# A change to a kernel

A Trainium2 kernel in raw Bass. Each change is traced through the code before it is run; then its result is given, and at the end why.

## The inputs

From the reference program:

~~~python
kernel_name = 'mk_sandwich_d2_jaxref_r8_255d4e'
~~~

The reference program's inputs, by name, type and shape:

~~~text
L0_attn_hidden_states: float32 [2, 1024, 256]
L0_attn_slope_rate: float32 [16, 1, 1]
L0_attn_w_qkv: float32 [6144, 256]
L0_attn_w_gate: float32 [2048, 256]
L0_attn_w_out: float32 [256, 2048]
L0_attn_norm_w: float32 [2048]
L0_ffn_gate_w: float32 [16, 256]
L0_ffn_w_gate_up: float32 [16, 256, 352]
L0_ffn_w_down: float32 [16, 176, 256]
L0_ffn_shared_gate_up: float32 [256, 704]
L0_ffn_shared_down: float32 [352, 256]
L1_attn_Wq: float32 [256, 256]
L1_attn_bq: float32 [256]
L1_attn_Wk: float32 [256, 32]
L1_attn_bk: float32 [32]
L1_attn_Wv: float32 [256, 32]
L1_attn_bv: float32 [32]
L1_attn_Wo: float32 [256, 256]
L1_attn_bo: float32 [256]
L1_ffn_w_gate_up: float32 [2048, 256]
L1_ffn_w_down: float32 [256, 1024]
~~~

## The kernel

This version passes the check below. Parts that the changes do not touch are left out, as marked.

~~~python
import math
import numpy as np
import concourse.bass as bass
from concourse import mybir
from concourse.alu_op_type import AluOpType as ALU
from contextlib import ExitStack
F32 = mybir.dt.float32
F32R = mybir.dt.float32r
BF16 = mybir.dt.bfloat16
I32 = mybir.dt.int32
ACT = mybir.ActivationFunctionType
AX = mybir.AxisListType
# ... lines 13 to 18 left out
SEGS = TOK // SEG
# ... lines 20 to 62 left out
    def sem(self, name):
        self.sems.append(self.stack.enter_context(self.nc.semaphore(f"{self.name}_{name}")))
        return self.sems[-1]
class Chain:
    def __init__(self, eng, sem, base=0):
        self.eng, self.sem, self.base, self.n = eng, sem, base, 0
# ... lines 69 to 78 left out
        self.keep = keep
# ... lines 80 to 116 left out
class Norms:
    ROUNDS = SEGS + 2
    def __init__(self, c, keep, tag, y, banks, z_all=None, pool_from=SEGS + 1):
        self.pool_from, self.added, self.z_y_ready = pool_from, c.sem(f"{tag}_added"), c.sem(f"{tag}_z_y")
        self.keep, self.y, self.banks, self.z_all = keep, y, banks, z_all
# ... lines 122 to 126 left out
        self.spread_ready, self.root_ready, self.affine_ready, self.z_x_ready, self.turned, self.high, self.low = (
            c.sem(f"{tag}_{n}") for n in ("spread", "root", "affine", "z_x", "turned", "high", "low"))
# ... lines 129 to 135 left out
    def dve_round(self, dve, chain, r, y_wait=None, split=True):
# ... lines 137 to 190 left out
    def act_high(self, act, g):
        for k in range(KT):
            act.wait_ge(self.turned, KT * g + k + 1)
# ... lines 194 to 202 left out
    def pe_turn(self, pe, g):
        pe.wait_ge(self.z_x_ready, g + 1)
        for k in range(KT):
# ... lines 206 to 209 left out
            last.then_inc(self.turned, 1)
class AttentionOutput:
    def __init__(self, c, keep, y):
        self.keep, self.y = keep, y
        keep.more = c.sb("more", [P, 2048])
        keep.expert_down = c.row[0:IH, :].rearrange("p (e n f) -> p e n f", e=NE, n=2)
# ... lines 216 to 254 left out
def linear_attention(nc, keep, x, slope, w_pairs, wout_pairs, norm_w, output, after):
    with Scope(nc, "lin") as c:
# ... lines 257 to 268 left out
        bank = c.banks(8)
        sem = c.sem
# ... lines 271 to 275 left out
        heads_sb, own, norms_own, zeroed = sem("heads"), sem("own"), sem("norms_own"), sem("zeroed")
# ... lines 277 to 453 left out
        def dve_pass(dve, hp, first, last, chain, norms_chain=None):
# ... lines 455 to 518 left out
        STEPS_FIRST, STEPS = 1 + 4 + 6 * (SEGS - 1), 4 + 6 * SEGS
        with nc.Block() as block:
# ... lines 521 to 546 left out
            def _(dve):
                chain = Chain(dve, own)
# ... lines 549 to 559 left out
                with dve.Fori(1, PAIRS - 1) as hp:
                    chain = Chain(dve, own, (hp - 1) * STEPS + STEPS_FIRST)
                    dve_pass(dve, hp, False, False, chain)
                    assert chain.n == STEPS
                chain = Chain(dve, own, (PAIRS - 2) * STEPS + STEPS_FIRST)
# ... lines 565 to 589 left out
    keep.x = c.sb("x", [P, TT, HID])
    keep.xT_hi = c.sb("xT_hi", [P, KT, TOK], F32R)
    keep.xT_lo = c.sb("xT_lo", [P, KT, TOK], F32R)
    keep.ident = c.sb("ident", [P, P])
# ... lines 594 to 636 left out
    def __init__(self, c, keep, tag, y, z=None, added=None):
# ... lines 638 to 687 left out
class TurnNorm:
    def __init__(self, c, keep, tag, z):
        self.keep, self.banks, self.z = keep, None, z
        self.z_ready, self.turned, self.high, self.low = (c.sem(f"{tag}_{n}") for n in ("z", "turned", "high", "low"))
# ... lines 692 to 694 left out
    def act_apply(self, act, g):
        act.wait_ge(self.affine.ready, g + 1)
        if g:
            act.wait_ge(self.turned, KT * g)
        apply(act, self.z, self.keep.x[:, g * TPS:(g + 1) * TPS, :], self.affine).then_inc(self.z_ready, 1)
    def pe_turn(self, pe, g):
        pe.wait_ge(self.z_ready, g + 1)
        for k in range(KT):
# ... lines 703 to 706 left out
            last.then_inc(self.turned, 1)
    def act_high(self, act, g):
        for k in range(KT):
            act.wait_ge(self.turned, KT * g + k + 1)
# ... lines 711 to 741 left out
class Swiglu:
    def __init__(self, nc, c, keep, y, banks, widths, start=0, weights=None, place=None):
        self.start = start
        place = place or c
        self.nc, self.keep, self.y, self.bank, self.widths = nc, keep, y, banks, widths
# ... lines 747 to 777 left out
    def act_step(self, act, g, j):
        n, w = (g - self.start) * self.J + j, self.widths[j]
        b = n % 2
        _, wide = self.tokens(g)
        act.wait_ge(self.g_mm, n + 1)
        if n >= 2:
            act.wait_ge(self.h_sb, n - 1)
        act.activation(self.silu[0:w, b, wide], self.bank[b][0:w, wide], ACT.Silu).then_inc(self.silu_sb, 1)
    def act_output(self, act, g):
        act.wait_ge(self.down_mm, (g - self.start + 1) * self.J)
        first, count = self.parts[g]
        for t in range(first, first + count, 2):
            act.activation(self.y[:, t:t + 2, :].rearrange("p t f -> p (t f)"), self.bank[4 + t % TPS // 2][:], ACT.Copy).then_inc(self.y_sb, 1)
    def dve_step(self, dve, chain, g, j):
        n, w = (g - self.start) * self.J + j, self.widths[j]
        b = n % 2
        _, wide = self.tokens(g)
        h, h_hi, h_lo = (a[0:w, b, wide] for a in (self.h, self.h_hi, self.h_lo))
        dve.wait_ge(self.silu_sb, n + 1)
        dve.wait_ge(self.u_mm, n + 1)
        chain.link(dve.tensor_tensor(h, self.silu[0:w, b, wide], self.bank[2 + b][0:w, wide], ALU.mult))
        if n >= 2:
            dve.wait_ge(self.down_mm, n - 1)
        chain.link(dve.tensor_copy(h_hi, h))
        dve.tensor_tensor(h_lo, h, h_hi.bitcast(F32), ALU.subtract).then_inc(self.h_sb, 1)
    def dve_product(self, dve, g, j):
        n, w = (g - self.start) * self.J + j, self.widths[j]
        b = n % 2
        _, wide = self.tokens(g)
        dve.wait_ge(self.silu_sb, n + 1)
        dve.wait_ge(self.u_mm, n + 1)
        if n >= 2:
            dve.wait_ge(self.h_sb, n - 1)
        dve.tensor_tensor(self.h[0:w, b, wide], self.silu[0:w, b, wide], self.bank[2 + b][0:w, wide], ALU.mult).then_inc(self.product_sb, 1)
    def act_round(self, act, g, j):
        n, w = (g - self.start) * self.J + j, self.widths[j]
        b = n % 2
        _, wide = self.tokens(g)
        act.wait_ge(self.product_sb, n + 1)
        if n >= 2:
            act.wait_ge(self.down_mm, n - 1)
        act.activation(self.h_hi[0:w, b, wide], self.h[0:w, b, wide], ACT.Copy).then_inc(self.rounded, 1)
    def dve_rest(self, dve, g, j):
        n, w = (g - self.start) * self.J + j, self.widths[j]
        b = n % 2
        _, wide = self.tokens(g)
        h, h_hi, h_lo = (a[0:w, b, wide] for a in (self.h, self.h_hi, self.h_lo))
        dve.wait_ge(self.product_sb, n + 1)
        dve.wait_ge(self.rounded, n + 1)
        dve.tensor_tensor(h_lo, h, h_hi.bitcast(F32), ALU.subtract).then_inc(self.h_sb, 1)
    def pe_up(self, pe, g, j):
        n, w = (g - self.start) * self.J + j, self.widths[j]
        b = n % 2
        toks, wide = self.tokens(g)
        if g == self.start and not self.split_before:
            pe.wait_ge(self.up_lo, 2 * j + 2)
        if n >= 2:
            pe.wait_ge(self.h_sb, n - 1)
        for cols, to, sem in zip(self.columns(j), (self.bank[b], self.bank[2 + b]), (self.g_mm, self.u_mm)):
            for f in range(KT):
                last = three_passes(self.nc, to[0:w, wide], (self.w_hi[:, f, cols], self.w_lo[:, f, cols]),
                                    (self.keep.xT_hi[:, f, toks], self.keep.xT_lo[:, f, toks]), f == 0, f == KT - 1)
            last.then_inc(sem, 1)
    def pe_down(self, pe, g, j):
        n, w = (g - self.start) * self.J + j, self.widths[j]
        b = n % 2
        pe.wait_ge(self.h_sb, n + 1)
        if g == self.start and not self.split_before:
            pe.wait_ge(self.down_lo, j + 1)
        if g > self.start and j == 0:
            pe.wait_ge(self.y_sb, 2 * min(g - self.start, SEGS - 1 - self.start))
        first, count = self.parts[g]
        for t in range(count):
            to = self.bank[4 + (first + t) % TPS // 2][:, t % 2 * HID:(t % 2 + 1) * HID]
            toks = slice(t * P, (t + 1) * P)
            last = three_passes(self.nc, to, (self.h_hi[0:w, b, toks], self.h_lo[0:w, b, toks]), (self.d_hi[0:w, j, :], self.d_lo[0:w, j, :]),
                                j == 0 and t % 2 == 0, j == self.J - 1, skip=True)
        last.then_inc(self.down_mm, 1)
FFN = [P] * 8
LATE = 2
def feed_forward(nc, keep, y, before, turn, fetched, out):
    with Scope(nc, "ffn") as c:
        bank = c.banks(8)
        net = Swiglu(nc, c, keep, y, bank, FFN, weights=SwigluWeights(c, FFN, fetched))
        turn.banks = bank[6:8]
# ... lines 863 to 869 stand in the diff
            def _(sp):
                for g in range(SEGS + 1):
                    sp.wait_ge(after.added, g + 1)
                    first, count = net.parts[g]
                    at = slice(first, first + count)
                    sp.dma_start(out[:, at, :], keep.x[:, at, :]).then_inc(stored, DMA)
                sp.wait_ge(stored, (SEGS + 1) * DMA)
            @block.gpsimd
            def _(pool):
                chain = Chain(pool, pool_own)
                pool.memset(after.affine.power[:], -0.5).then_inc(after.affine.powered, 1)
                before.affine.scale_and_shift(pool, chain, 1)
                before.add(pool, 1)
                for g in range(SEGS):
                    if g + 1 < SEGS:
                        turn.affine.scale_and_shift(pool, chain, g + 1)
                    if g:
                        after.affine.scale_and_shift(pool, chain, g - 1)
                        after.add(pool, g - 1)
                    if g + 2 < SEGS:
                        before.affine.scale_and_shift(pool, chain, g + 2)
                        before.add(pool, g + 2)
                after.pool_scale_first(pool)
            @block.vector
            def _(dve):
                chain = Chain(dve, own)
                net.dve_low(dve, 0)
                for half in range(2):
                    before.statistics(dve, chain, 1, half)
                net.dve_low(dve, 1)
                for g in range(SEGS):
                    late = LATE if g == 0 else 0
                    for j in range(J):
                        if g == 0 and j + 2 < J:
                            net.dve_low(dve, j + 2)
                        net.dve_step(dve, chain, g, j)
# ... lines 906 to 915 left out
                for j in range(J):
                    net.dve_step(dve, chain, SEGS, j)
# ... lines 918 to 928 left out
            def _(act):
                net.act_high(act, 0)
                net.act_high(act, 1)
                for g in range(SEGS):
                    late = LATE if g == 0 else 0
                    for j in range(J):
                        if g == 0 and j + 2 < J:
                            net.act_high(act, j + 2)
                        net.act_step(act, g, j)
# ... lines 938 to 946 left out
                        if j == 1 and g:
                            net.act_output(act, g - 1)
                        if j == 7 and g + 2 < SEGS:
                            before.act_apply(act, g + 2)
                for j in range(J):
                    net.act_step(act, SEGS, j)
                    if j == 1:
                        net.act_output(act, LAST)
                net.act_output(act, SEGS)
                after.act_root_second(act)
            @block.tensor
            def _(pe):
                for g in range(SEGS):
                    pe.wait_ge(turn.low, KT * (g + 1))
                    for j in range(J):
                        net.pe_up(pe, g, j)
                        if j >= 2 or g:
                            n = g * J + j - 2
                            net.pe_down(pe, n // J, n % J)
                        if j == (3 + LATE if g == 0 else 3) and g + 1 < SEGS:
                            turn.pe_turn(pe, g + 1)
                for j in range(J):
                    net.pe_up(pe, SEGS, j)
                    n = SEGS * J + j - 2
                    net.pe_down(pe, n // J, n % J)
                for j in (J - 2, J - 1):
                    net.pe_down(pe, SEGS, j)
# ... lines 974 to 978 left out
class Router:
    def __init__(self, nc, c, keep, banks, place):
        self.nc, self.keep = nc, keep
# ... lines 982 to 1002 left out
        self.before, self.every = c.sb("before", [P, P], BF16), c.sb("every", [P, P], BF16)
# ... lines 1004 to 1029 left out
        made, upto, before = self.made, self.upto, self.before
# ... lines 1031 to 1062 left out
    def pe_tokens(self, pe, b):
        pe.wait_ge(self.row_hot_ready, b + 1)
        pe.wait_ge(self.token_hot_ready, b + 1)
        for t in range(TT):
            last = pe.matmul(self.tokens_bank[:, 0:2 * SLOT_TILES].rearrange("p (a s) -> p a s", a=2), self.row_hot[b][:, t // 2, :, t % 2],
                             self.token_hot[b][:, :, t // 2, :, t % 2], start=b == 0 and t == 0, stop=b == 1 and t == TT - 1, skip_group_check=True)
        last.then_inc(self.tokens_mm, 1)
# ... lines 1070 to 1133 left out
    def pe_ranks(self, pe):
        chosen, every, bank = self.chosen, self.every, self.ranks_bank
        pe.wait_ge(self.chosen_ready, 1)
        pe.wait_ge(self.made, 12)
        for t in range(TT):
            pe.matmul(bank[:, TT * NE:TT * NE + NE], every[:], chosen[:, t, :], start=t == 0, stop=t == TT - 1, skip_group_check=True)
        pe.matmul(bank[:, 0:TT * NE], self.before[:], chosen[:].rearrange("p t e -> p (t e)"), start=False, stop=False, skip_group_check=True)
        for t in range(TT - 1):
            later = TT - 1 - t
            last = pe.matmul(bank[:, (t + 1) * NE:TT * NE].rearrange("p (t e) -> p t e", e=NE), every[:],
                             chosen[:, t:t + 1, :].broadcast_to([P, later, NE]), start=False, stop=t == TT - 2, skip_group_check=True)
        last.then_inc(self.ranks, 1)
    def dve_slots(self, dve, chain):
        counts_over, tiles, tiles_to, base, rest, where_of, where = (
            self.counts_over, self.tiles, self.tiles_to, self.base, self.rest, self.where_of, self.where)
        dve.wait_ge(self.ranks, 1)
        per = lambda a: a.rearrange("p (e o) -> p e o", o=1).broadcast_to([P, NE, NE])
        along = lambda a: a.rearrange("p (o e) -> p o e", o=1).broadcast_to([P, NE, NE])
        chain.link(dve.tensor_copy(base[:], self.ranks_bank[:, TT * NE:TT * NE + NE]))
        chain.link(dve.tensor_tensor(counts_over[:], per(base[:]), along(self.thresholds[:]), ALU.is_gt))
        chain.link(dve.tensor_reduce(tiles[:], counts_over[:], AX.X, ALU.add))
        chain.link(dve.tensor_tensor(counts_over[:], self.upto[:], along(tiles[:]), ALU.mult))
        chain.link(dve.tensor_reduce(tiles_to[:], counts_over[:], AX.X, ALU.add))
        chain.link(dve.tensor_tensor(base[:], tiles_to[:], tiles[:], ALU.subtract))
        chain.link(dve.tensor_scalar(base[:], base[:], float(P), None, ALU.mult))
        chain.link(dve.tensor_tensor(rest[:], self.ranks_bank[:, 0:TT * NE].rearrange("p (t e) -> p t e", e=NE), self.over_t(base[:]), ALU.add))
        both = rest.rearrange("p (b t) e -> p b t e", b=1).broadcast_to([P, 2, TT, NE])
        slots = self.keep.slots[:]
        chain.link(dve.tensor_tensor(where_of, both, self.ones, ALU.mult))
        chain.link(dve.tensor_reduce(where[:], where_of, AX.X, ALU.add))
        chain.link(dve.tensor_copy(slots, where[:]))
        chain.step(dve.tensor_scalar(self.row_i[:], slots, P - 1, None, ALU.bitwise_and))
        chain.link(dve.tensor_scalar(self.tile_i[:], slots, P.bit_length() - 1, None, ALU.logical_shift_right))
        dve.tensor_copy(self.row_b[:], self.row_i[:]).then_inc(self.rows_ready, 1)
        dve.tensor_copy(self.tile_b[:], self.tile_i[:]).then_inc(self.rows_ready, 1)
    def dve_passed(self, dve, chain):
        ends = self.tiles_to[0:1, :].rearrange("p (o e) -> p o e", o=1).broadcast_to([1, SLOT_TILES, NE])
        numbers = self.tile_no[:].rearrange("p (i o) -> p i o", o=1).broadcast_to([1, SLOT_TILES, NE])
        dve.wait_ge(self.token_hot_ready, 2)
        chain.link(dve.tensor_tensor(self.passed[:], numbers, ends, ALU.is_ge))
    def dve_tiles(self, dve, chain):
        chain.link(dve.tensor_reduce(self.expert_f[:], self.passed[:], AX.X, ALU.add))
# ... lines 1176 to 1182 stand in the diff
    LOADS = 6
    def __init__(self, c, keep, net, banks, tokens_x, sorted_y):
        self.keep, self.bank, self.tokens_x, self.sorted_y = keep, banks, tokens_x, sorted_y
        self.up, self.down_w = keep.expert_up, keep.expert_down
        flat = lambda a: a[:].rearrange("p b t -> p (b t)")
        def tiles(place, start, count, width):
            return [place[:, start + b * width:start + (b + 1) * width] for b in range(count)]
        self.xs = [keep.spare[:, b, :] for b in range(self.X)]
        self.xT = [a.rearrange("p (k t) -> p k t", k=KT) for a in tiles(flat(net.silu), 0, 2, KT * P)]
        self.silu = tiles(flat(net.silu), 2 * KT * P, 2, INNER)
        self.hT = [a[0:IH, :].rearrange("p (i t) -> p i t", i=2) for a in tiles(flat(net.h), 0, 2, 2 * P)]
        self.h = tiles(flat(net.h), 4 * P, 2, INNER)
        self.ys = tiles(net.weights.loaded, 0, self.X, HID)
        self.xs_in, self.stored = keep.xs_in, [c.sem(f"stored{b}") for b in range(self.X)]
        self.down_in, self.x_turned, self.xT_sb, self.gu_mm, self.silu_sb, self.h_sb, self.h_turned, self.hT_sb, self.y_mm, self.ys_sb = (
            c.sem(n) for n in ("experts_down_in", "x_turned", "xT", "gu_mm", "silu_sb", "h_sb", "h_turned", "hT", "y_mm", "ys"))
    def sp_load(self, sp, w_down, first, end):
        sp.dma_start(self.down_w[:, first:end], w_down[first:end].rearrange("e i n f -> i e n f")).then_inc(self.down_in, DMA)
    def sp_store(self, sp):
        N, X = self.N, self.X
        for i in range(N):
            sp.wait_ge(self.ys_sb, i + 1)
            sp.dma_start(self.sorted_y[i * P:(i + 1) * P, :], self.ys[i % X]).then_inc(self.stored[i % X], DMA)
        for b in range(X):
            sp.wait_ge(self.stored[b], len(range(b, N, X)) * DMA)
    def pool_gather(self, pool):
        X = self.X
        for i in range(self.N):
            if i >= X:
                pool.wait_ge(self.x_turned, i - X + 1)
            pool.indirect_dma_start(out=self.xs[i % X], out_offset=None, in_=self.tokens_x,
                                    in_offset=bass.IndirectOffsetOnAxis(ap=self.keep.slot_token[:, i:i + 1], axis=0)).then_inc(self.xs_in[i % X], DMA)
    def pe(self, pe):
        N, X, keep, bank = self.N, self.X, self.keep, self.bank
# ... lines 1217 to 1270 left out
        N, bank = self.N, self.bank
# ... lines 1272 to 1283 left out
    def dve(self, dve):
        N, X, bank = self.N, self.X, self.bank
        for i in range(N + 2):
# ... lines 1287 to 1297 left out
            if i >= 2:
                n = i - 2
                dve.wait_ge(self.y_mm, n + 1)
                if n >= X:
                    dve.wait_ge(self.stored[n % X], n // X * DMA)
                dve.tensor_copy(self.ys[n % X], bank[6 + n % 2][:, 0:HID]).then_inc(self.ys_sb, 1)
def close_attention_and_route(nc, keep, y, output, norms, w_up, w_down, gate_w, tokens_x, expert_up):
    keep.route = y, output, norms, w_up, w_down, gate_w, expert_up
def experts(nc, keep, expert_down, tokens_x, sorted_y):
    y, output, norms, w_up, w_down, gate_w, expert_up = keep.route
    with Scope(nc, "route") as c:
        bank = c.banks(8)
        normed = norms.z_all
        keep.spare = norms.z_y[:]
        norms.banks = bank[6:8]
        net = Swiglu(nc, c, keep, y, bank, SHARED, weights=keep.shared)
        net.product_sb, net.rounded = c.sem("product"), c.sem("rounded")
        router = Router(nc, c, keep, (bank[4], bank[5], bank[6], bank[7]), net.weights.loaded)
        stored, own = c.sem("stored"), c.sem("own")
# ... lines 1317 to 1319 left out
        STEPS = [(g, j) for g in range(SHARED_EARLY) for j in range(J)]
        with nc.Block() as block:
            @block.sync
            def _(sp):
                router.load(sp, gate_w)
# ... lines 1325 to 1328 left out
                for g in range(SEGS):
                    sp.wait_ge(norms.z_x_ready, g + 1)
                    at = slice(g * TPS, (g + 1) * TPS)
                    sp.dma_start(tiles[:, at, :], normed[:, at, :]).then_inc(stored, DMA)
                sp.wait_ge(stored, SEGS * DMA)
                sp.wait_ge(norms.turned, KT * SEGS)
                work.sp_load(sp, expert_down, 0, 4)
                work.sp_load(sp, expert_down, 4, 8)
                sp.wait_ge(router.tokens_mm, 1)
                work.sp_load(sp, expert_down, 8, 10)
                work.sp_load(sp, expert_down, 12, 14)
                sp.wait_ge(work.xs_in[1], DMA)
                work.sp_load(sp, expert_down, 10, 12)
                work.sp_load(sp, expert_down, 14, 16)
                work.sp_store(sp)
            @block.gpsimd
            def _(pool):
                router.pool_constants(pool)
                pool.wait_ge(stored, SEGS * DMA)
                pool.wait_ge(router.slot_token_ready, 1)
                work.pool_gather(pool)
            @block.vector
            def _(dve):
                chain = Chain(dve, own)
                dve.memset(router.gate[:], 0.0).then_inc(router.zeroed, 1)
                output.dve_factor(dve, L, bank[0:2])
                router.dve_gate(dve)
                norms.dve_low(dve, 0)
                norms.dve_round(dve, chain, L, lambda half: dve.wait_ge(output.y_ready, 2 * L + half + 1), split=False)
                norms.dve_low(dve, 1)
                norms.dve_round(dve, chain, L + 1, split=False)
                norms.dve_low(dve, 2)
                net.dve_low(dve, 0)
                net.dve_low(dve, 1)
                norms.dve_low(dve, 3)
                net.dve_low(dve, 2)
                router.dve_shift(dve, chain)
                router.dve_scores(dve, chain)
                net.dve_product(dve, *STEPS[0])
                net.dve_product(dve, *STEPS[1])
                net.dve_rest(dve, *STEPS[0])
                router.dve_choose(dve, chain, 0)
# ... lines 1371 to 1390 stand in the diff
            def _(act):
                output.act_root(act, L)
                router.act_gate(act)
                norms.act_high(act, 0)
                output.act_take(act, L, bank[0:2])
                for j in range(J):
                    net.act_high(act, j)
                norms.act_root(act, L, split=False)
                router.act_logits(act, 0)
                norms.act_high(act, 1)
                router.act_score(act, 0)
                norms.act_apply(act, L)
                router.act_logits(act, 1)
                norms.act_root(act, L + 1, split=False)
                norms.act_high(act, 2)
                router.act_score(act, 1)
                norms.act_apply(act, L + 1)
                router.act_logits(act, 2)
                norms.act_high(act, 3)
                router.act_score(act, 2)
                router.act_logits(act, 3)
                router.act_score(act, 3)
                router.act_exp(act)
                net.act_step(act, *STEPS[0])
                net.act_step(act, *STEPS[1])
                net.act_round(act, *STEPS[0])
# ... lines 1417 to 1430 stand in the diff
                output.pe_sums(pe, L, bank[0:2])
                norms.pe_turn(pe, 0)
                output.pe_turn(pe, L, bank[0:2])
                for g in range(SEGS):
                    if g:
                        norms.pe_turn(pe, g)
                        router.pe_turn(pe, g - 1)
                    pe.wait_ge(norms.low, KT * (g + 1))
                    router.pe_logits(pe, g)
                net.pe_up(pe, *STEPS[0])
# ... lines 1441 to 1461 stand in the diff
    keep.expert_of = c.sb("expert_of", [1, SLOT_TILES], I32)
    keep.slot_token = c.sb("slot_token", [P, SLOT_TILES], I32)
    keep.arrived = [c.sem(f"arrived{t}") for t in range(TT)]
    keep.xs_in = [c.sem(f"xs_in{b}") for b in range(4)]
    keep.k_moved = [c.sem(f"k_moved{b}") for b in range(BATCH)]
    keep.stored, keep.last_added = c.sem("stored"), c.sem("last_added")
    keep.k_zero, keep.v_zero, keep.v_one = c.sem("k_zero"), c.sem("v_zero"), c.sem("v_one")
def lay_out_moe(gate_w, w_gate_up, w_down):
    return {"gw": np.ascontiguousarray(gate_w.reshape(NE, KT, P).transpose(2, 1, 0)),
            "wgu": np.ascontiguousarray(w_gate_up.reshape(NE, KT, P, 2 * INNER).transpose(0, 2, 1, 3)),
            "wdn": np.ascontiguousarray(w_down.reshape(NE, 2, IH, HID).transpose(0, 2, 1, 3))}
WH, WD, WG, WIN = 16, 16, 2, 32
REP = WH // WG
STEP = WIN // 2
USED = SEQ // WIN * STEP + STEP
WPAIRS = SEQ // WIN // 2
GD = WG * WD
RR = REP // 4
class WindowWeights:
    def __init__(self, c):
        sb = c.sb
        self.wq, self.wq_hi, self.wq_lo = sb("wq", [P, KT, HID]), sb("wq_hi", [P, KT, HID], F32R), sb("wq_lo", [P, KT, HID], F32R)
        self.wkv, self.wkv_hi, self.wkv_lo = sb("wkv", [P, KT, P]), sb("wkv_hi", [P, KT, P], F32R), sb("wkv_lo", [P, KT, P], F32R)
        self.wo, self.bo = sb("wo", [P, RR, HID]), sb("bo", [P, HID])
        self.bq, self.bkv = sb("bq", [P, RR]), sb("bkv", [2 * GD, 1])
        self.zero, self.arrived, self.split_hi, self.split_lo = (c.sem(n) for n in ("wkv_zero", "win_arrived", "win_split_hi", "win_split_lo"))
    def sp_load(self, sp, w):
        loads = [(self.wq[:], w["Wq"].rearrange("(k p) n -> p k n", p=P))]
        loads += [(self.wkv[:, :, n * GD:(n + 1) * GD], w[name].rearrange("(k p) n -> p k n", p=P)) for n, name in enumerate(("Wk", "Wv"))]
        loads += [(self.bkv[n * GD:(n + 1) * GD, :], w[name]) for n, name in enumerate(("bk", "bv"))]
# ... lines 1492 to 1510 left out
class GroupNorm:
    def __init__(self, c, tag, keep, y, tiles, z, turned, power, by_tile=False, by_dve=()):
        self.keep, self.y, self.tiles, self.n, self.power = keep, y, tiles, len(tiles), power
        self.by_tile, self.by_dve = by_tile, by_dve
        sb = lambda n, shape: c.sb(f"{tag}_{n}", shape)
        kinds = "yx" if turned else "y"
# ... lines 1517 to 1519 left out
        self.added, self.turned, self.high, self.low = (c.sem(f"{tag}_{n}") for n in ("added", "turned", "high", "low"))
# ... lines 1521 to 1584 left out
    def pe_turn(self, pe, banks):
        for j in range(TPS):
            self.pe_wait_x(pe, j)
            for k in range(KT):
                last = pe.transpose(banks[k][:, j * P:(j + 1) * P], self.part("x", j)[:, k * P:(k + 1) * P], self.keep.ident[:])
                if j == TPS - 1:
                    last.then_inc(self.turned, 1)
    def pe_turn_tail(self, pe, bank):
# ... lines 1593 to 1596 left out
        last.then_inc(self.turned, 1)
    def act_high(self, act, banks):
        at, _ = self.columns()
        for k in range(KT):
            act.wait_ge(self.turned, k + 1)
# ... lines 1602 to 1604 left out
    def act_high_tail(self, act, bank):
        act.wait_ge(self.turned, KT + 1)
# ... lines 1607 to 1617 left out
    keep.sorted_y = sorted_y
def window_attention(nc, keep, y, weights, before, turn, fetched, w):
    with Scope(nc, "tail") as c:
# ... lines 1621 to 1624 left out
        bank = c.banks(8)
        with Scope(nc, "tail_h") as c_h:
            net = Swiglu(nc, c, keep, y, bank, SHARED, SHARED_EARLY, keep.shared, c_h)
            net.split_before = True
        oP = sb("oP", [P, BATCH, RR, WPAIRS * 2 * WIN])
        own, pool_own, taken = c.sem("own"), c.sem("pool_own"), c.sem("taken")
        turned = bank[6:8]
        turn.banks = turned
        RING, AHEAD = 8, 3
        got = keep.acc[:].rearrange("p s k t -> p (s k t)").rearrange("p (b r f) -> p b r f", b=2, r=RING)
        z = {"y": [spare, before.z[:, 0:1, :]], "x": [turn.z, before.z[:, 1:2, :]]}
        power, powered, table = sb("power", [P, USED_TILES]), c.sem("powered"), sb("table", [P, 1])
        used = [GroupNorm(c, f"used{b}", keep, y, list(range(b * PER_BATCH, b * PER_BATCH + USED_TILES)), z, True, power, b == 0, (2, 3) if b == 0 else ()) for b in range(BATCH)]
        rest = [GroupNorm(c, f"rest{b}", keep, y, list(range(b * PER_BATCH + USED_TILES, (b + 1) * PER_BATCH)), z, False, power) for b in range(BATCH)]
        ORDER = [t for group in used + rest for t in group.tiles]
        STEPS = [(g, j) for g in range(SHARED_EARLY, SEGS) for j in range(net.J)]
        arrived = keep.arrived
        wq_hi, wq_lo, wkv_hi, wkv_lo = weights.wq_hi, weights.wq_lo, weights.wkv_hi, weights.wkv_lo
        wo, bo, bq, bkv = weights.wo, weights.bo, weights.bq, weights.bkv
        qT = sb("qT", [P, BATCH, RR, USED])
        kvT = keep.squares[0:2 * GD, 0:BATCH * USED].rearrange("p (b t) -> p b t", b=BATCH)
        q2 = sb("q2", [P, REP, WPAIRS * WIN])
        k2 = keep.more.rearrange("p (h g n) -> p h g n", h=2, g=WG)
        VS = 2 * GD + 2 * WG
        v2 = sb("v2", [P, BATCH, WPAIRS, VS])
        vdup = oP[:, 1].rearrange("p r n -> p (r n)").rearrange("p (m h g k) -> p m h g k", m=WPAIRS, h=2, g=WG)
        less, prob = ([a[:, x, :] for x in range(2)] for a in (net.silu, net.h))
        pT, raw_o = [sb(f"pT{x}", [P, SEG])[:] for x in range(2)], [sb(f"raw_o{x}", [P, 4, VS])[:] for x in range(2)]
        most, inv = ([sb(f"{n}{x}", [P, SEG // WIN]) for x in range(2)] for n in ("most", "inv"))
        o = [sb(f"o{x}", [P, 4 * 2 * GD])[:] for x in range(2)]
        k_zero, v_zero, v_one = keep.k_zero, keep.v_zero, keep.v_one
        vdup_sb, oP_sb = (c.sem(n) for n in ("vdup", "oP"))
        q3_sb = [c.sem(f"q3_{n}") for n in range(BATCH * RR)]
        q_mm, kv_mm, v_mm, q_sb, kv_sb, v_sb = (c.sem(n) for n in ("q_mm", "kv_mm", "v_mm", "q_sb", "kv_sb", "v_sb"))
        s_mm, most_sb, less_sb, prob_sb, t_mm, pT_sb, o_mm, raw_o_sb, inv_sb, o_sb, y_mm, y_sb = (
            c.sem(n) for n in ("s_mm", "most", "less", "prob", "t_mm", "pT", "o_mm", "raw_o", "inv", "o", "y_mm", "y_done"))
        k_moved, q_moved = keep.k_moved, [c.sem(f"q_moved{n}") for n in range(BATCH * RR)]
        HALF = USED // 2
        JOBS = [(b, rr, mq) for b in range(BATCH) for mq in range(4) for rr in range(RR)]
        NJ, NB = len(JOBS), len(JOBS) // BATCH
        kv_bank, q_bank, v_bank, tail_bank = (bank[0:2], turned), (bank[2:4], turned), (bank[5], bank[7]), (bank[2], bank[5])
        rows = lambda b, half, n=1: slice(b * 2 * GD + half * GD, b * 2 * GD + (half + n) * GD)
        by_window = lambda a: a.rearrange("p (w k) -> p w k", k=WIN)
        spread_w = lambda a: a.rearrange("p (w o) -> p w o", o=1).broadcast_to([P, SEG // WIN, WIN])
        pair = lambda n: JOBS[n][0] * TT // 4 + JOBS[n][2]
        PARTS = (slice(0, 4), slice(4, WPAIRS))
        def arranged(n, part):
            b, rr = n // RR, n % RR
            return (q3[rows(b, 0, 2), rr, PARTS[part]].rearrange("p m r q -> p r m q"),
                    q2[rows(b, 0, 2), rr * 4:rr * 4 + 4, :].rearrange("p r (m q) -> p r m q", q=WIN)[:, :, PARTS[part], :])
        def move_q(eng, b, rr, rs):
            eng.wait_ge(q_sb, 2 * (b * RR + rr) + 2)
            for r in rs:
                for half in range(2):
                    eng.dma_start(q2[rows(b, half), rr * 4 + r, :],
                                  qT[r * GD:(r + 1) * GD, b, rr, half * STEP:half * STEP + WPAIRS * WIN]).then_inc(q_moved[b * RR + rr], DMA)
        def value_blocks(b):
            for half in range(2):
                for g in range(WG):
                    at = (half * WG + g) * WIN
                    col = half * GD + g * WD
                    yield (v2[at:at + WIN, b, :, col:col + WD],
                           v_bank[b][at:at + WIN, :].rearrange("p (m n) -> p m n", n=GD)[:, :, g * WD:(g + 1) * WD])
        with nc.Block() as block:
            @block.sync
            def _(sp):
                weights.sp_load(sp, w)
                sp.wait_ge(k_zero, 1)
                for b in range(BATCH):
                    sp.wait_ge(kv_sb, 2 * b + 2)
                    for half in range(2):
                        for g in range(WG):
                            at = b * 2 * GD + half * GD + g * WD
                            sp.dma_start(k2[at:at + WD, half, g, :], kvT[g * WD:(g + 1) * WD, b, half * STEP:half * STEP + WPAIRS * WIN]).then_inc(k_moved[b], DMA)
                    for rr in range(RR):
# ... lines 1700 to 1708 left out
            def _(pool):
                chain = Chain(pool, pool_own)
# ... lines 1711 to 1745 left out
                        c1.add(pool)
                    if n == 7:
                        before.affine.scale_and_shift(pool, chain, 0)
                    if n == 11:
                        turn.affine.scale_and_shift(pool, chain, 0)
            @block.vector
            def _(dve):
                chain = Chain(dve, own)
                (a, b), (c0, c1) = used, rest
                def weigh(group, *places):
                    for i in places:
                        t = group.tiles[i]
                        n = ORDER.index(t)
                        if t // TPS >= SHARED_EARLY:
                            dve.wait_ge(net.y_sb, 2 * (t // TPS - SHARED_EARLY + 1))
                        dve.wait_ge(arrived[t], 2 * DMA)
                        chain.link(dve.scalar_tensor_tensor(y[:, t, :], got[:, 0, n % RING, :], keep.weight1[:, t:t + 1], y[:, t, :], ALU.mult, ALU.add))
                        dve.scalar_tensor_tensor(y[:, t, :], got[:, 1, n % RING, :], keep.weight2[:, t:t + 1], y[:, t, :], ALU.mult, ALU.add).then_inc(taken, 1)
                        dve.wait_ge(taken, n + 1)
                        group.dve_stats(dve, chain, "y", i)
                def arrange(n, part):
                    dve.wait_ge(q_moved[n], 8 * DMA)
                    to, source = arranged(n, part)
                    dve.tensor_copy(to, source).then_inc(q3_sb[n], 1)
                dve.memset(k2[:], 0.0).then_inc(k_zero, 1)
                dve.memset(v2[:], 0.0).then_inc(v_zero, 1)
                dve.wait_ge(v_zero, 1)
                for i in range(2 * WG):
                    dve.memset(v2[i * WIN:(i + 1) * WIN, :, :, 2 * GD + i:2 * GD + i + 1], 1.0).then_inc(v_one, 1)
                net.dve_step(dve, chain, *STEPS[0])
# ... lines 1776 to 1791 stand in the diff
                b.dve_known(dve, chain, "y")
                b.dve_apply(dve, "y", range(b.n), b.z_ready["y"])
                b.dve_x(dve, chain)
                arrange(0, 0)
                for i in range(NJ + 7):
                    if i < NJ:
                        x = i % 2
                        scores = by_window(bank[x][:])
                        dve.wait_ge(s_mm, i + 1)
                        dve.tensor_reduce(most[x][:], scores, AX.X, ALU.max).then_inc(most_sb, 1)
                        dve.wait_ge(most_sb, i + 1)
                        if i >= 2:
                            dve.wait_ge(prob_sb, i - 1)
                        dve.tensor_tensor(by_window(less[x]), scores, spread_w(most[x][:]), ALU.subtract).then_inc(less_sb, 1)
                    if i == NJ - 1:
                        before.add(dve, 0)
                        dve.wait_ge(before.added, 1)
                        for half in range(2):
                            turn.statistics(dve, chain, 0, half)
                    if i == 0:
                        arrange(0, 1)
                    if i < 3:
                        weigh(c0, i)
                    if i == 2:
                        c0.dve_known(dve, chain, "y")
                        b.dve_low(dve, turned)
                        b.dve_low_tail(dve, tail_bank[1])
                    if 3 <= i < 6:
                        weigh(c1, i - 3)
                    if i == 5:
# ... lines 1822 to 1851 left out
            def _(act):
                (a, b), (c0, c1) = used, rest
                def take_kv(b):
                    for n in range(2):
                        act.wait_ge(kv_mm, 2 * b + n + 1)
                        act.activation(kvT[:, b, n * HALF:(n + 1) * HALF], kv_bank[b][n][0:2 * GD, 0:HALF], ACT.Identity, bias=bkv[:, 0:1]).then_inc(kv_sb, 1)
                def take_q(b, rr):
                    for n in range(2):
                        i = (b * RR + rr) * 2 + n
                        act.wait_ge(q_mm, i + 1)
                        act.activation(qT[:, b, rr, n * HALF:(n + 1) * HALF], q_bank[b][n][:, 0:HALF], ACT.Identity, bias=bq[:, rr:rr + 1]).then_inc(q_sb, 1)
                def duplicate(b):
                    act.wait_ge(kv_sb, 2 * b + 2)
                    if b:
                        act.wait_ge(v_mm, b)
                    for half in range(2):
                        v = kvT[GD:2 * GD, b, half * STEP:half * STEP + WPAIRS * WIN].rearrange("p (m k) -> p m k", k=WIN)
                        for g in range(WG):
                            last = act.activation(vdup[GD:2 * GD, :, half, g, :], v, ACT.Copy)
                    last.then_inc(vdup_sb, 1)
                def values(b):
                    act.wait_ge(v_one, 2 * WG)
                    act.wait_ge(v_mm, b + 1)
                    for to, source in value_blocks(b):
                        last = act.activation(to, source, ACT.Copy)
                    last.then_inc(v_sb, 1)
                def arrange(n, part):
                    act.wait_ge(q_moved[n], 8 * DMA)
                    to, source = arranged(n, part)
                    act.activation(to, source, ACT.Copy).then_inc(q3_sb[n], 1)
                net.act_step(act, *STEPS[0])
                net.act_step(act, *STEPS[1])
# ... lines 1884 to 1893 stand in the diff
                take_kv(0)
                take_q(0, 0)
                move_q(act, 0, 0, (2, 3))
                take_q(0, 1)
                duplicate(0)
                act.wait_ge(powered, 1)
                act.activation(table[:], power[:, 0:1], ACT.Exp)
                values(0)
                arrange(1, 0)
                for i in range(NJ + 4):
                    if i == 1:
                        act.wait_ge(a.turned, KT + 1)
                        b.act_apply(act, "x", range(b.n))
                    if i == 2:
                        b.act_high(act, turned)
                        b.act_high_tail(act, tail_bank[1])
                    if i == 4:
                        take_kv(1)
                    if i in (5, 6):
                        take_q(1, i - 5)
                    if i == 5:
                        duplicate(1)
                    if i == 7:
                        values(1)
                    if i < NJ:
                        act.wait_ge(less_sb, i + 1)
                        if i >= 2:
                            act.wait_ge(t_mm, i - 1)
                        act.activation(prob[i % 2], less[i % 2], ACT.Exp, scale=float(WD) ** -0.5).then_inc(prob_sb, 1)
                    if i == 2:
                        arrange(1, 1)
# ... lines 1925 to 1954 left out
            def _(pe):
# ... lines 1956 to 1961 left out
                def project_kv(b):
                    pe.wait_ge(used[b].low, KT + 1)
                    pe.wait_ge(weights.split_lo, 2)
                    for n in range(2):
                        project(kv_bank[b][n], wkv_hi, wkv_lo, slice(0, P), b, n).then_inc(kv_mm, 1)
                def project_q(b, rr):
                    for n in range(2):
# ... lines 1969 to 1973 left out
                        project(q_bank[b][n], wq_hi, wq_lo, slice(rr * P, (rr + 1) * P), b, n).then_inc(q_mm, 1)
                def turn_v(b):
# ... lines 1976 to 1978 left out
                    for m in range(WPAIRS):
                        last = pe.transpose(v_bank[b][:, m * GD:(m + 1) * GD], vdup[GD:2 * GD, m, :, :, :].rearrange("p h g k -> p (h g k)"),
                                            keep.ident[GD:2 * GD, GD:2 * GD])
                    last.then_inc(v_mm, 1)
                for n, step in enumerate(STEPS):
                    net.pe_up(pe, *step)
                    if n >= 2:
                        net.pe_down(pe, *STEPS[n - 2])
                net.pe_down(pe, *STEPS[-2])
                used[0].pe_turn(pe, turned)
                pe.wait_ge(net.h_sb, len(STEPS) - 1)
                used[0].pe_turn_tail(pe, tail_bank[0])
                net.pe_down(pe, *STEPS[-1])
# ... lines 1992 to 1994 left out
                pe.wait_ge(net.y_sb, 2 * (SEGS - SHARED_EARLY))
                turn_v(0)
                for i in range(NJ + 7):
# ... lines 1998 to 2033 left out
                    if i == 1:
                        pe.wait_ge(used[0].low, KT + 1)
                        used[1].pe_turn(pe, turned)
                        pe.wait_ge(v_sb, 1)
                        used[1].pe_turn_tail(pe, tail_bank[1])
# ... lines 2039 to 2064 left out
    keep = Keep()
# ... lines 2066 to 2084 left out
                before, turn = AddNorm(c_window, keep, "before", y), TurnNorm(c_window, keep, "turn", c_window.sb("turn_z", [P, TPS, HID])[:])
# ... lines 2086 to 2110 left out
~~~

## The check

Each version is built for the chip and then run in the instruction-level simulator with its race detector on. The run must end, and the outputs must be finite and agree with the reference within bounds. A version can fail by a data race, a semaphore race, a deadlock, NaN or inf, wrong values, a read of memory that it has not written, or a refusal by the build. The simulator fills memory that was never written with NaN and refuses most reads of bytes that still belong to an earlier tile.

## Change 1, to the kernel above

~~~diff
--- before.py
+++ after.py
@@ -863,7 +863,7 @@
         LAST = SEGS - 1
         net.parts[LAST], net.parts[LAST + 1] = (LAST * TPS, 2), (LAST * TPS + 2, 2)
         after = AddNorm(c, keep, "after", y, keep.spare, keep.last_added)
-        own, pool_own, stored = c.sem("own"), c.sem("pool_own"), keep.stored
+        own, pool_own, stored = keep.ffn_own, c.sem("pool_own"), keep.stored
         J = net.J
         with nc.Block() as block:
             @block.sync
@@ -1176,7 +1176,7 @@
         chain.link(dve.tensor_scalar(self.expert_f[:], self.expert_f[:], float(NE - 1), None, ALU.min))
         dve.tensor_copy(self.keep.expert_of[:], self.expert_f[:]).then_inc(self.tiles_ready, 1)
 SHARED = [P, P, 2 * INNER - 2 * P]
-SHARED_EARLY = SEGS // 2
+SHARED_EARLY = 1
 class Experts:
     X = 4
     N = SLOT_TILES
@@ -1371,20 +1371,14 @@
                 router.dve_choose(dve, chain, 1)
                 net.dve_product(dve, *STEPS[2])
                 net.dve_rest(dve, *STEPS[1])
-                net.dve_rest(dve, *STEPS[2])
                 router.dve_slots(dve, chain)
-                net.dve_product(dve, *STEPS[3])
                 router.dve_row_one_hot(dve, 0)
                 router.dve_token_one_hot(dve, chain, 0)
-                net.dve_rest(dve, *STEPS[3])
                 router.dve_row_one_hot(dve, 1)
                 router.dve_token_one_hot(dve, chain, 1)
-                net.dve_product(dve, *STEPS[4])
-                net.dve_product(dve, *STEPS[5])
+                net.dve_rest(dve, *STEPS[2])
                 router.dve_tokens(dve, chain)
-                net.dve_rest(dve, *STEPS[4])
                 router.dve_passed(dve, chain)
-                net.dve_rest(dve, *STEPS[5])
                 router.dve_tiles(dve, chain)
                 work.dve(dve)
             @block.scalar
@@ -1417,14 +1411,7 @@
                 net.act_step(act, *STEPS[2])
                 net.act_round(act, *STEPS[1])
                 net.act_round(act, *STEPS[2])
-                net.act_step(act, *STEPS[3])
-                net.act_round(act, *STEPS[3])
                 net.act_output(act, 0)
-                net.act_step(act, *STEPS[4])
-                net.act_step(act, *STEPS[5])
-                net.act_round(act, *STEPS[4])
-                net.act_round(act, *STEPS[5])
-                net.act_output(act, SHARED_EARLY - 1)
                 work.act(act)
             @block.tensor
             def _(pe):
@@ -1441,21 +1428,16 @@
                 router.pe_turn(pe, L)
                 net.pe_up(pe, *STEPS[1])
                 net.pe_up(pe, *STEPS[2])
+                router.pe_ranks(pe)
                 net.pe_down(pe, *STEPS[0])
-                router.pe_ranks(pe)
-                net.pe_up(pe, *STEPS[3])
                 net.pe_down(pe, *STEPS[1])
-                net.pe_up(pe, *STEPS[4])
+                router.pe_tokens(pe, 0)
+                router.pe_tokens(pe, 1)
                 net.pe_down(pe, *STEPS[2])
-                router.pe_tokens(pe, 0)
-                net.pe_up(pe, *STEPS[5])
-                router.pe_tokens(pe, 1)
-                net.pe_down(pe, *STEPS[3])
-                net.pe_down(pe, *STEPS[4])
-                net.pe_down(pe, *STEPS[5])
                 pe.wait_ge(router.tiles_ready, 1)
                 work.pe(pe)
 def moe_keep(keep, c):
+    keep.ffn_own = c.sem("ffn_own")
     keep.weight1, keep.weight2 = c.sb("weight1", [P, TT]), c.sb("weight2", [P, TT])
     keep.slots = c.sb("slots", [P, 2, TT], I32)
     keep.slot1, keep.slot2 = (keep.slots[:, b, :] for b in range(2))
@@ -1776,16 +1758,20 @@
                 net.dve_step(dve, chain, *STEPS[1])
                 weigh(a, 0, 1)
                 weights.dve_low(dve)
+                net.dve_step(dve, chain, *STEPS[2])
                 weigh(a, 2)
-                net.dve_step(dve, chain, *STEPS[2])
-                weigh(a, 3, 4)
+                net.dve_step(dve, chain, *STEPS[3])
+                weigh(a, 3)
+                net.dve_step(dve, chain, *STEPS[4])
+                weigh(a, 4)
                 a.dve_known(dve, chain, "y")
-                net.dve_step(dve, chain, *STEPS[3])
+                net.dve_step(dve, chain, *STEPS[5])
                 a.dve_x_by_tile(dve, chain)
-                net.dve_step(dve, chain, *STEPS[4])
+                net.dve_step(dve, chain, *STEPS[6])
                 a.dve_apply(dve, "x", a.by_dve, a.z_dve)
-                net.dve_step(dve, chain, *STEPS[5])
+                net.dve_step(dve, chain, *STEPS[7])
                 weigh(b, 0, 1)
+                net.dve_step(dve, chain, *STEPS[8])
                 a.dve_low(dve, turned)
                 a.dve_low_tail(dve, tail_bank[0])
                 weigh(b, 2, 3, 4)
@@ -1884,10 +1870,14 @@
                 weights.act_high(act)
                 for step in STEPS[2:5]:
                     net.act_step(act, *step)
-                net.act_output(act, SHARED_EARLY)
+                net.act_output(act, 1)
+                net.act_step(act, *STEPS[5])
                 a.act_apply(act, "y", range(a.n))
-                net.act_step(act, *STEPS[5])
+                net.act_step(act, *STEPS[6])
+                net.act_step(act, *STEPS[7])
+                net.act_output(act, 2)
                 a.act_apply(act, "x", (0, 1, 4))
+                net.act_step(act, *STEPS[8])
                 a.act_high(act, turned)
                 a.act_high_tail(act, tail_bank[0])
                 net.act_output(act, SEGS - 1)
~~~

### Trace

1. The hunks, in order.
 - feed_forward: `own` becomes `keep.ffn_own`.
 - `SHARED_EARLY` goes from `SEGS // 2` to 1. This changes the length of `STEPS` in both scopes, `start` of the second Swiglu, and the waits that name it.
 - experts, vector, scalar and tensor queues: steps 3 to 5 are removed. `dve_rest(STEPS[2])` moves after the token one-hots, `pe_ranks` before down 0, and both `pe_tokens` before down 2. Banks 0 to 5 and the router banks are touched.
 - moe_keep: creates `ffn_own`.
 - window_attention, vector and scalar queues: nine steps are interleaved with `weigh` and the norm calls. Banks 0 to 5, bank[2] as `tail_bank[0]`, `h_sb`, `y_sb` and `down_mm` are touched.

2. Sizes. In the old code the experts queues named `STEPS[0]` to `STEPS[5]` with J = 3 (`SHARED` has three widths), so `SEGS // 2` is 2 and SEGS is 4 (or 5). The old window list ended at `STEPS[5]`, so SEGS is 4. The new experts list has 3 steps (g = 0); the new window list has 9 (g = 1, 2, 3), and the code names `STEPS[8]`. The counts agree.

3. `ffn_own`: is it a shared counter? The printed lines use it only in `chain = Chain(dve, own)` of feed_forward, with base 0. The call of moe_keep is left out. No second incrementer is printed.

4. Experts, is there a cycle? PE runs up1, up2, ranks, down0, down1, tokens 0 and 1, down2.
 - up2 waits `h_sb` 1, from `dve_rest(STEPS[0])`, which DVE issues before the chooses.
 - ranks waits `chosen_ready`, supplied by DVE in its choose calls ahead of `dve_product(STEPS[2])`.
 - `dve_slots` waits `ranks`; PE reaches that without needing step 2.
 - The tokens calls wait for one-hots that DVE issues before `dve_rest(STEPS[2])`.
 - down2 waits `h_sb` 3, from that rest. The rest waits `rounded` 3, and ACT's third round waits `down_mm` 1, from down0.
 The chain is acyclic.

5. Experts buffers. Product 2 overwrites h[0] after `h_sb` 1, which rest 0 posts after `rounded` 1, so both readers of the old h[0] are done. `h_hi[0]` is rewritten after `down_mm` 1, and `h_lo[0]` after `rounded` 3, which follows it. `act_output(0)` waits `down_mm` 3 and is followed by `work.act`, so scratch over `net.h` or `net.silu` written by ACT comes after all their uses. DVE's own scratch writes follow rest 2, which waited for the last ACT round.

6. Do the tokens calls now break an open accumulation? They stand between down1 and down2, which accumulate in bank[4] and bank[5]. The assignment of `tokens_bank` in Router is left out. In the old order, down3 started banks 4 and 5 afresh with nothing shown making it follow `dve_tokens`, which suggests another bank, but the deciding line is not printed. The guards inside `work.pe` are left out too.

7. Window, `y_sb`. With start = 1, `pe_down` for g = 2, j = 0 waits 2 * min(1, 2) = 2; for g = 3 it waits 4. `act_output(1)`, (2) and (3) wait `down_mm` 3, 6 and 9 and bring `y_sb` to 2, 4 and 6. `pe.wait_ge(net.y_sb, 2 * (SEGS - SHARED_EARLY))` is 6. Consistent.

8. Window, cycles. `weigh(a, 4)` has t = 4, so it waits `y_sb` 2. That needs ACT's steps 2 to 4 and down2; act_step 4 needs `h_sb` 3, already posted by DVE step 2. The batch-1 tile 8 in `weigh(b, 0, 1)` (taking PER_BATCH as 8) waits `y_sb` 4, from `act_output(2)`, which needs down5, hence `h_sb` 6, hence DVE step 5, earlier on that queue. ACT's x apply needs `a.dve_x_by_tile`, before DVE step 6; DVE step 8 needs ACT step 8, after that apply. No cycle shows; the Pool lines are left out.

9. Window, last trips on PE. For n = 8: `net.pe_up` with b = 8 % 2 = 0 writes g to bank[0] and u to bank[2]; then down6. After the loop come down7, `used[0].pe_turn(pe, turned)` in banks 6 and 7, `pe.wait_ge(net.h_sb, len(STEPS) - 1)`, and `used[0].pe_turn_tail(pe, tail_bank[0])`. `tail_bank` is `(bank[2], bank[5])`, so the tail goes to bank[2].

10. Is u of the last step still live there? In the old list of six, the last step was n = 5, with b = 1 and u in bank[3]; bank[2] belonged to step 4. Waiting `h_sb` 5 proved step 4 finished, so bank[2] was free. In the new list the wait is `h_sb` 8, which proves DVE step 7 done (bank[3]). Step 8's u in bank[2] is read by `dve.tensor_tensor(h, self.silu[0:w, b, wide], self.bank[2 + b][0:w, wide], ALU.mult)`, and of the `h_sb` counts the first to show its completion is 9.

11. Does another wait close it? The tail needs the x part of tile index 4, applied by ACT in `a.act_apply(act, "x", (0, 1, 4))`, before `net.act_step(act, *STEPS[8])`. The DVE part for (2, 3) comes before step 7. DVE posts `h_sb` 8 in step 7, then runs `weigh(b, 0, 1)`, and only then step 8. So every printed condition for the transpose is met before the DVE read of bank[2], and none after it. The lines of `pe_turn_tail` (1593 to 1596) are partly left out; the wait on `h_sb` just outside it is the one written for this bank.

12. Overlap. A transpose writes PSUM through PE, and the Trainium skill says a TensorE write and a VectorE read of one bank and quadrant at once is a collision, even at other columns. The tail also overwrites u when it wins, so step 8 would multiply by transposed x. PE's order does not help, as the reader is DVE.

13. Is bank[0] similar? `kv_bank[0]` uses bank[0:2] for `project_kv(0)`, which waits `used[0].low`, posted by `a.dve_low` after DVE step 8. That one is closed.

14. Weighing. The certain finding is in bank[2]: the step count went from even to odd, while the wait `len(STEPS) - 1` and `tail_bank[0]` were left alone. The PE tail transpose and DVE's read of u in step 8 are unordered. The race detector should report it before any output comparison; wrong values would be the later symptom. The forecast is a data race on PSUM.

Verdict before the run: it fails with a data race (chance of passing: 6 in 100).

### Result

The version failed with a data race.

~~~text
PsumBankConflict: PSUM bank conflict (core 0): DVE READ(tail_bank2) and the earlier PE WRITE(tail_bank2) both use PSUM bank 2, partitions 0-31, and nothing orders them: the earlier instruction is PE instruction #4438 and engine DVE is only synchronized with PE instructions through #4404.
Prior Instruction I-9068 :  PE Matmult out=[dt.float32@tail_bank2_set+16:[[512, 128], [1, 16]]] in=[dt.float32@keep_ident_set:[[128, 16], [1, 16]], dt.float32@window_before_z_set+384:[[1024, 16], [1, 128]]] start_tensor_calc=True stop_tensor_calc=True is_transpose=True tile_size=(32, 128) tile_position=(0, 0)  update:S[tail_used0_turned]++1
Current Instruction I-8185 : DVE TensorTensor wait:S[tail_u_mm]>=9 out=[dt.float32@tail_h_set:[[1024, 96], [1, 512]]] in=[dt.float32@tail_silu_set:[[1024, 96], [1, 512]], dt.float32@tail_bank2_set:[[512, 96], [1, 512]]] op=AluOpType.mult  update:S[tail_own]++1
~~~

## Why change 1 failed

Another version passed the same check. Against the failing version:

~~~diff
--- before.py
+++ after.py
@@ -1644,7 +1644,7 @@
         HALF = USED // 2
         JOBS = [(b, rr, mq) for b in range(BATCH) for mq in range(4) for rr in range(RR)]
         NJ, NB = len(JOBS), len(JOBS) // BATCH
-        kv_bank, q_bank, v_bank, tail_bank = (bank[0:2], turned), (bank[2:4], turned), (bank[5], bank[7]), (bank[2], bank[5])
+        kv_bank, q_bank, v_bank, tail_bank = (bank[0:2], turned), (bank[2:4], turned), (bank[5], bank[7]), (bank[3], bank[5])
         rows = lambda b, half, n=1: slice(b * 2 * GD + half * GD, b * 2 * GD + (half + n) * GD)
         by_window = lambda a: a.rearrange("p (w k) -> p w k", k=WIN)
         spread_w = lambda a: a.rearrange("p (w o) -> p w o", o=1).broadcast_to([P, SEG // WIN, WIN])
~~~

Nine window steps make the last one n = 8, so b = 0 and its up product sits in bank[2], read by `dve.tensor_tensor(h, self.silu[0:w, b, wide], self.bank[2 + b][0:w, wide], ALU.mult)`. The tail transpose also writes bank[2] through `tail_bank`. Its guard, `pe.wait_ge(net.h_sb, len(STEPS) - 1)`, now asks for 8, which proves DVE step 7 finished and says nothing of step 8. With six steps the last was n = 5, in bank[3], and the wait for 5 covered step 4, the last user of bank[2]. That parity protected the passing kernel.

The message names this pair: PE I-9068, a transpose into tail_bank2, and DVE I-8185, waiting `S[tail_u_mm]>=9`, the ninth step. DVE is synchronized with PE only through #4404, while the write is #4438.

The repair sets `tail_bank[0]` to bank[3]. Step 7 used it last, and `h_sb` 8 covers that, so the fault is cured.

The rule comes from the message and the Trainium skill's PSUM page: a TensorE write and a VectorE read of one bank and quadrant at once collide. A chip could be harmed too (not run): a collision, or, if the transpose lands first, multiplication by transposed values, as the code shows.

The trace in hindsight. The forecast was right. Steps 10 and 11 decided it: the count going from six to nine moves the last step's up product into bank[2], and `h_sb` 8 covers only step 7. The message confirms the pair and that no other wait orders it, which settles the doubt over the partly left-out `pe_turn_tail`. Step 4's account of what the ranks and tokens calls wait for rested partly on left-out choose and one-hot bodies; step 6 left `tokens_bank` open, and step 8 the Pool lines. The repaired version keeps those orders and passes, so the check objects to none of them.

To carry over. When a change alters the number of steps that alternate between two PSUM banks, recompute which bank the last step uses and check that waits written as count minus one still cover the bank reused afterwards.
